# A change to a kernel

A Trainium2 kernel in raw Bass. Each change is traced through the code before it is run; then its result is given, and at the end why.

## The inputs

From the reference program:

~~~python
kernel_name = 'mk_recurrent_d1_jaxref_r8_c5c083'
~~~

The reference program's inputs, by name, type and shape:

~~~text
L0_attn_query: float32 [16, 256, 128]
L0_attn_W_qkv: float32 [384, 128]
L0_attn_b_qkv: float32 [384]
L0_attn_W_out: float32 [128, 128]
L0_attn_b_out: float32 [128]
L0_attn_weight_q: float32 [16, 3, 8]
L0_attn_weight_v: float32 [16, 3, 8]
L0_ffn_gate_W: float32 [128, 8]
L0_ffn_gate_b: float32 [8]
L0_ffn_W1: float32 [8, 128, 256]
L0_ffn_b1: float32 [8, 256]
L0_ffn_W2: float32 [8, 256, 128]
L0_ffn_b2: float32 [8, 128]
L0_ffn_ln_gamma: float32 [128]
L0_ffn_ln_beta: float32 [128]
~~~

## The kernel

This version passes the check below. Parts that the changes do not touch are left out, as marked.

~~~python
from contextlib import ExitStack
import numpy as np
import concourse.bass as bass
from concourse import mybir
F32 = mybir.dt.float32
BF16 = mybir.dt.bfloat16
I32 = mybir.dt.int32
U32 = mybir.dt.uint32
ALU = mybir.AluOpType
ACT = mybir.ActivationFunctionType
AX_X = mybir.AxisListType.X
P = 128
E = 8
H = 256
TOKENS = 16 * 256
TILES = TOKENS // P
GT = 8
GROUPS = TILES // GT
ST = 4
STEPS = TILES // ST
K = 2
REG = TOKENS + P
ROWS = (E + 1) * REG
EXPERT_TILES = TILES - 1 + E
RING = 8
UNROLL = 8
NORM_V = (5, 2, 2, 2)
BEFORE = 4
BETWEEN = 5
WARM = (14, 4, 0)
POOL_GATES = (0, 2, 4)
GATE_N = 64
GATE_FROM = 6
LN_GROUPS = ((0, 1), (1, 2), (2, GROUPS))
PAIR = 2
TABLE = 48
W1_COLS = H + 2
ROW1 = P + 4
ROW2 = 2 * P + 2
NOWHERE = 1.0e6
EPS = 1e-5
# ... lines 42 to 56 left out
LEVELS = ((0, 16), (16, 32), (32, 64), (64, 128))
def consts():
    pad1 = np.zeros((P, ROW1), np.float32)
    pad1[:, P] = pad1[:, P + 3] = NOWHERE
    pad2 = np.zeros((P, ROW2), np.float32)
    pad2[:, 2 * P + 1] = NOWHERE
    p, t = np.arange(P), np.arange(TILES)
    line = np.concatenate([np.arange(E), np.tile(np.arange(E) * REG, K),
                           np.tril(np.ones((E, E))).ravel(), np.arange(EXPERT_TILES)]).astype(np.float32)
    square = {"identity": np.eye(P), "haar": haar_matrix(), "before": np.triu(np.ones((P, P)), 1),
              "tok": t[None, :] * P + p[:, None], "lines": np.tile(line, (P, 1))}
    return {"consts": np.concatenate([np.asarray(v, np.float32) for v in square.values()], axis=1),
            "haar_t": np.ascontiguousarray(haar_matrix().T), "pad1": pad1, "pad2": pad2}
def build(nc, io, out):
    ctx = ExitStack()
    with ctx:
        def sb(name, shape, dt=F32):
            return ctx.enter_context(nc.sbuf_tensor(name, shape, dt))
        def sem(name):
            return ctx.enter_context(nc.semaphore(name))
        rows1_dram = nc.dram_tensor("rows1", [ROWS, ROW1], F32).ap()
        rows2_dram = nc.dram_tensor("rows2", [ROWS, ROW2], F32).ap()
        z_dram = nc.dram_tensor("z_by_token", [TOKENS, P], F32).ap()
        b2_dram = nc.dram_tensor("b2_parts", [3, E, P], BF16).ap()
        wq, wv, wo = (sb(n, [P, P]) for n in ("wq", "wv", "wo"))
        vectors_bc = sb("vectors_bc", [P, 3 * P])
        bo_bc, gamma_bc, beta_bc = (vectors_bc[:, n * P:(n + 1) * P] for n in range(3))
        gw = sb("gw", [P, GATE_N])
        gb_bc = sb("gb_bc", [P, E])
# ... lines 86 to 88 left out
        before = sb("before_sb", [P, P], BF16)
        ones = sb("ones", [P, P], BF16)
        LINE = E + K * E + E * E + EXPERT_TILES
# ... lines 92 to 98 left out
        iota_t = lines[:, E + K * E + E * E:]
        pad1, pad2 = sb("pad1_sb", [P, ROW1]), sb("pad2_sb", [P, ROW2])
        eps_col = sb("eps_col", [P, 1])
        warm = sb("warm", [P, 1])
        w2 = sb("w2_sb", [P, E * 2 * P])
# ... lines 104 to 111 left out
        rows = [sb(f"rows_{b}", [P, GT, ROW1]) for b in range(GROUPS)]
        slot1 = [sb(f"slot1_{b}", [P, GT], I32) for b in range(GROUPS)]
        stats = sb("stats", [P, TILES, 6])
        moments = sb("moments", [P, TILES, 2])
        dev = sb("dev", [P, TILES])
        rstd = sb("rstd", [P, TILES])
        shift = sb("shift", [P, TILES])
        xt = [sb(f"xt_{u}", [P, ST * P]) for u in range(2)]
# ... lines 120 to 126 left out
        total = sb("total", [P, GT])
        places = sb("places", [P, GT, K * E])
        chosen = sb("chosen", [P, GT, K, E])
        slots = sb("slots", [P, GT, K])
        carry = sb("carry", [P, K * E])
        qw = [sb(f"qw_{b}", [P, ST * P]) for b in range(2)]
        prod = [sb(f"prod_{b}", [P, ST * P]) for b in range(2)]
        y_sb = [sb(f"y_sb_{b}", [P, ST * P]) for b in range(2)]
        counts = sb("counts", [1, K * E])
        counts_i = sb("counts_i", [1, K * E], I32)
        n_tiles = sb("n_tiles", [1, K * E])
        tri = sb("tri", [1, K, E, E])
        ends = sb("ends", [1, K, E])
        past = sb("past", [1, K, EXPERT_TILES, E])
        past_n = sb("past_n", [1, K, EXPERT_TILES, E])
        t_expert = sb("t_expert", [1, K, EXPERT_TILES])
        t_start = sb("t_start", [1, K, EXPERT_TILES])
        t_row = sb("t_row", [1, K, EXPERT_TILES])
        table_row = sb("table_row", [1, K * TABLE], I32)
        table_expert = sb("table_expert", [1, K * TABLE], I32)
        pad_at = sb("pad_at", [1, K * E], I32)
        row_in = [sb(f"row_in_{j}", [P, ROW2]) for j in range(RING)]
        row_out = [sb(f"row_out_{j}", [P, ROW2]) for j in range(RING)]
        place = [sb(f"place_{j}", [P, 1], I32) for j in range(RING)]
        et = [sb(f"et_{b}", [P, P]) for b in range(2)]
        hid = [sb(f"hid_{b}", [P, 2 * P]) for b in range(2)]
        res = [sb(f"res_{b}", [P, P]) for b in range(2)]
        cent = [sb(f"cent_{b}", [P, P]) for b in range(4)]
        st2 = [sb(f"st2_{b}", [P, 6]) for b in range(2)]
        mv2 = [sb(f"mv2_{b}", [P, 2]) for b in range(2)]
        std2 = [sb(f"std2_{b}", [P, 1]) for b in range(2)]
        rstd2 = [sb(f"rstd2_{b}", [P, 1]) for b in range(2)]
        z = sb("z", [P, TILES * P])
        bank = [ctx.enter_context(nc.psum_tensor(f"bank{i}", [P, 512], F32)) for i in range(8)]
        ps_x, ps_lg, ps_rk, ps_q, ps_v, ps_y, ps_s = bank[0:2], bank[2], bank[3], bank[4], bank[5], bank[6], bank[7]
        ps_t, ps_h, ps_o = bank[0:2], bank[2:4], bank[4:6]
        x_in = [sem(f"x_in_{g}") for g in range(GROUPS + 1)]
        const_in = sem("const_in")
        att_in = sem("att_in")
        late_in = sem("late_in")
        b_in = sem("b_in")
        zeroed = sem("zeroed")
        set_up = sem("set_up")
        b_parts = sem("b_parts")
        b_stored = sem("b_stored")
        b_loaded = sem("b_loaded")
        stats_done = sem("stats_done")
        moments_done = sem("moments_done")
        dev_done = sem("dev_done")
        rstd_done = sem("rstd_done")
        shift_done = sem("shift_done")
        xn_done = sem("xn_done")
        xn_act = sem("xn_act")
# ... lines 180 to 197 left out
        meta_done = sem("meta_done")
        sent = [sem(f"sent_{b}") for b in range(GROUPS)]
        hx_psum = sem("hx_psum")
        hx_sbuf = sem("hx_sbuf")
# ... lines 202 to 205 left out
        y_psum = sem("y_psum")
        y_sbuf = sem("y_sbuf")
        s_psum = sem("s_psum")
        s_sbuf = sem("s_sbuf")
        table_step = sem("table_step")
        table_done = sem("table_done")
        pads_known = sem("pads_known")
        pads1 = sem("pads1")
        pads2 = sem("pads2")
        class Pass:
            def __init__(self, k):
                self.k = k
                self.rows_in = [sem(f"p{k}_rows_in_{j}") for j in range(RING)]
                self.sent = [sem(f"p{k}_sent_{j}") for j in range(RING)]
                self.et_psum = sem(f"p{k}_et_psum")
                self.et_sbuf = sem(f"p{k}_et_sbuf")
                self.hid_psum = sem(f"p{k}_hid_psum")
                self.hid_sbuf = sem(f"p{k}_hid_sbuf")
                self.o_psum = sem(f"p{k}_o_psum")
                self.o_read = sem(f"p{k}_o_read")
                self.row_done = sem(f"p{k}_row_done")
                self.row_read = self.row_done if k == 0 else sem(f"p{k}_row_read")
                self.scattering = sem(f"p{k}_scattering")
                if k == 1:
                    self.stats = sem(f"p{k}_stats")
                    self.moments = sem(f"p{k}_moments")
                    self.std = sem(f"p{k}_std")
                    self.rstd = sem(f"p{k}_rstd")
                    self.cent = sem(f"p{k}_cent")
        passes = [Pass(0), Pass(1)]
        def tail_order():
            gated_steps = 0
            for n in range(BETWEEN, STEPS + 1):
                yield "attention", n
                while n >= GATE_FROM and gated_steps < min(2 * (n - GATE_FROM + 1), n):
                    yield "gate", gated_steps
                    gated_steps += 1
            for n in range(gated_steps, STEPS):
                yield "gate", n
        z_in = [sem(f"z_in_{n}") for n in range(STEPS)]
        silu_done = sem("silu_done")
        gated = [sem(f"gated_{n}") for n in range(STEPS)]
        out_stored = sem("out_stored")
        query_v = io["query"].rearrange("b l d -> (b l) d").rearrange("(t p) d -> p t d", p=P)
        out_v = out.rearrange("b l d -> (b l) d").rearrange("(t p) d -> p t d", p=P)
        z_v = z_dram.rearrange("(t p) d -> p t d", p=P)
        def cols(ap, t, n=1):
            return ap[:, t * P:(t + n) * P]
        def by_tile(ap, n):
            return ap.rearrange("p (t c) -> p t c", t=n)
        def entries(eng, table, k, first, n):
            top = (E - 1) if table is table_expert else E * REG
            width = E if table is pad_at else TABLE
            _, values = nc.values_load_multi_w_load_instructions(
                table[0:1, bass.ds(first + k * width, n)], engines=[eng.engine], min_val=0, max_val=top,
                skip_runtime_bounds_check_because="VectorE clamps every entry to this range")
            return values
        def fill(eng, k, dst, pad, done):
            for at in entries(eng, pad_at, k, 0, E):
                eng.dma_start(dst[bass.ds(at, P), :], pad[:, :]).then_inc(done, 16)
        def tiles(eng, first, end, step, table=None, k=0, ahead=0):
            def turn(t0, i, n):
                loaded = []
                def entry(j):
                    if not loaded:
                        loaded.extend(entries(eng, table, k, t0 + ahead, n))
                    return loaded[j]
                for j in range(n):
                    step(t0 + j, i + (first + j) // RING, (first + j) % RING, lambda j=j: entry(j))
            loops = (end - first) // UNROLL
            with eng.Fori(0, loops) as i:
                turn(i * UNROLL + first, i * (UNROLL // RING), UNROLL)
            rest = first + loops * UNROLL
            if rest < end:
                turn(rest, loops * (UNROLL // RING), end - rest)
        def haar_beside(n):
            return {0: (GROUPS, GROUPS + 1), 1: (GROUPS + 2,), 2: (GROUPS + 3,)}.get(n, ())
        def gate_step(eng, n):
            eng.wait_ge(silu_done, n + 1)
            eng.wait_ge(s_sbuf, n + 1)
            eng.tensor_tensor(cols(z, n * ST, ST), cols(z, n * ST, ST), cols(s, n * ST, ST), ALU.mult)\
                .then_inc(gated[n], 1)
            eng.wait_ge(gated[n], 1)
            eng.tensor_tensor(cols(z, n * ST, ST), cols(z, n * ST, ST), cols(x, n * ST, ST), ALU.add)\
                .then_inc(gated[n], 1)
        block = ctx.enter_context(nc.Block())
        @block.sync
        def _(sp):
            for u in range(2):
                sp.dma_start(by_tile(cols(x, u * ST, ST), ST), query_v[:, u * ST:(u + 1) * ST, :]).then_inc(x_in[u], 16)
            for g in range(1, GROUPS):
                sp.dma_start(by_tile(cols(x, g * GT, GT), GT), query_v[:, g * GT:(g + 1) * GT, :])\
                    .then_inc(x_in[g + 1], 16)
            loads = [(wq[:, :], io["wq_t"]), (wv[:, :], io["wv_t"]), (wo[:, :], io["wo_t"]),
                     (haar_t[:, :], io["haar_t"]), (att_cols[:, :], io["att_cols"]),
                     (vectors_bc[:, :], io["vectors"].rearrange("(a n) -> a n", a=1).to_broadcast([P, 3 * P]))]
            for dst, src in loads:
# ... lines 303 to 322 left out
            fill(sp, 1, rows2_dram, pad2, pads2)
            for ps in passes:
                src, width = (rows1_dram, ROW1) if ps.k == 0 else (rows2_dram, ROW2)
                def load_rows(t, turn, j, row):
                    sp.dma_start(row_in[j][:, 0:width], src[bass.ds(row, P), :]).then_inc(ps.rows_in[j], 16)
                sp.wait_ge(table_done, ps.k + 1)
                first = entries(sp, table_row, ps.k, 0, RING)
                if ps.k == 0:
                    for g in range(GROUPS):
                        sp.wait_ge(sent[g], 16 * GT)
                    sp.wait_ge(pads1, 16 * (E + 1))
                else:
                    for j in range(RING):
                        sp.wait_ge(passes[0].sent[j], 16 * len(range(j, EXPERT_TILES, RING)))
                    sp.wait_ge(pads2, 16 * (E + 1))
                    sp.wait_ge(passes[0].row_read, EXPERT_TILES)
                for t, row in enumerate(first):
                    load_rows(t, 0, t, row)
                def step(t, turn, j, row):
                    row = row()
                    sp.wait_ge(ps.row_read, t - RING + 1)
                    load_rows(t, turn, j, row)
                tiles(sp, RING, EXPERT_TILES, step, table_row, ps.k)
            for j in range(RING):
                sp.wait_ge(passes[1].sent[j], 16 * len(range(j, EXPERT_TILES, RING)))
            for n in range(STEPS):
                sp.dma_start(by_tile(cols(z, n * ST, ST), ST), z_v[:, n * ST:(n + 1) * ST, :]).then_inc(z_in[n], 16)
# ... lines 350 to 355 left out
        def _(pool):
            pool.memset(b2[:, :].bitcast(I32), 0).then_inc(zeroed, 1)
            pool.memset(ones[:, :], 1.0).then_inc(zeroed, 1)
            pool.memset(gw[:, :], 0.0).then_inc(zeroed, 1)
            pool.memset(eps_col[:, :], EPS).then_inc(zeroed, 1)
            for g in range(GROUPS):
                pool.wait_ge(meta_done, g + 1)
                for t in range(GT):
                    pool.indirect_dma_start(
                        out=rows1_dram[:, :], out_offset=bass.IndirectOffsetOnAxis(ap=slot1[g][:, t:t + 1], axis=0),
                        in_=rows[g][:, t, :], in_offset=None,
                        bounds_check=ROWS - 1, oob_is_err=False).then_inc(sent[g], 16)
            for ps in passes:
                dst, width, last = (rows2_dram, ROW2, ROWS - 1) if ps.k == 0 else (z_dram, P, TOKENS - 1)
                def step(t, turn, j, _):
                    pool.wait_ge(ps.row_done, t + 1)
                    pool.sem_inc(ps.scattering, 1)
                    pool.indirect_dma_start(
                        out=dst[:, :], out_offset=bass.IndirectOffsetOnAxis(ap=place[j][:, 0:1], axis=0),
                        in_=row_out[j][:, 0:width], in_offset=None,
                        bounds_check=last, oob_is_err=False).then_inc(ps.sent[j], 16)
                tiles(pool, 0, EXPERT_TILES, step)
            for n in POOL_GATES:
                gate_step(pool, n)
        @block.tensor
        def _(pe):
            def transposes(g):
                for u in range(2):
                    if g > u + 1:
                        pe.wait_ge(hx_sbuf, g - 1 - (g - u) % 2)
                    for t in range(ST):
                        at = ST * u + t
                        if at < NORM_V[g]:
                            pe.wait_ge(xn_done, sum(NORM_V[:g]) + at + 1)
                        else:
                            pe.wait_ge(xn_act, GT * g + at + 1 - sum(NORM_V[:g + 1]))
                        mm = pe.transpose(cols(ps_x[u], t), rows[g][:, ST * u + t, 0:P], ident[:, :])
                    mm.then_inc(xt_psum, 1)
            def gate(g):
                if g:
                    pe.wait_ge(logits_sbuf, g)
                for u in range(2):
                    pe.wait_ge(xt_sbuf, 2 * g + u + 1)
                    for t in range(ST):
                        at = (ST * u + t) * GATE_N
                        mm = pe.matmul(ps_lg[:, at:at + GATE_N], cols(xt[u], t), gw[:, :], start=True, stop=True)
                mm.then_inc(logits_psum, 1)
            def haar_coefs(n):
                if n < GROUPS:
                    pe.wait_ge(xt_sbuf, 2 * min(n + 1, GROUPS - 1) + n % 2 + 1)
                if n >= 2:
                    pe.wait_ge(hx_sbuf, n - 1)
                for t in range(ST):
                    at = ST * n + t
                    mm = pe.matmul(cols(ps_x[n % 2], t), rows[at // GT][:, at % GT, 0:P], haar[:, :],
                                   start=True, stop=True)
                mm.then_inc(hx_psum, 1)
# ... lines 413 to 429 left out
            def q_of(n):
                if n:
                    pe.wait_ge(qw_done, n)
                pe.wait_ge(hx_sbuf, n + 1)
                pe.matmul(ps_q[:, :], wq[:, :], hx[n][:, :], start=True, stop=True).then_inc(q_psum, 1)
            def v_of(n):
                if n:
                    pe.wait_ge(prod_done, n)
                pe.matmul(ps_v[:, :], wv[:, :], hx[n][:, :], start=True, stop=True).then_inc(v_psum, 1)
            def y_of(n):
                pe.wait_ge(prod_done, n + 1)
                if n:
                    pe.wait_ge(y_sbuf, n)
                for t in range(ST):
                    mm = pe.matmul(cols(ps_y, t), cols(prod[n % 2], t), wo[:, :], start=True, stop=True)
                mm.then_inc(y_psum, 1)
            def s_of(n):
                pe.wait_ge(y_sbuf, n + 1)
                if n:
                    pe.wait_ge(s_sbuf, n)
                pe.matmul(ps_s[:, :], haar_t[:, :], y_sb[n % 2][:, :], start=True, stop=True).then_inc(s_psum, 1)
            def attention(n):
                if 0 < n < STEPS:
                    q_of(n)
                if n:
                    y_of(n - 1)
                if n < STEPS:
                    v_of(n)
                if n:
                    s_of(n - 1)
                for later in haar_beside(n):
                    haar_coefs(later)
            def keep_warm(n):
                for _ in range(n):
                    pe.matmul(ps_s[:, :], ones[:, :], ones[:, None, :].to_broadcast([P, 4, P]), start=True, stop=True)
# ... lines 465 to 487 left out
            for ps in passes:
                def turn_rows(turn, j):
                    pe.wait_ge(ps.rows_in[j], 16 * (turn + 1))
                    pe.transpose(ps_t[j % 2][:, 0:P], row_in[j][:, 0:P], ident[:, :]).then_inc(ps.et_psum, 1)
                def layer1(t, j):
                    pe.wait_ge(ps.et_sbuf, t + 1)
                    for c in range(2):
                        mm = pe.matmul(cols(ps_h[j % 2], c), cols(w1[j % 4], c), et[j % 2][:, :], start=True, stop=True)
                    mm.then_inc(ps.hid_psum, 1)
                def layer2(t, j, expert, fresh=False):
                    pe.wait_ge(ps.hid_sbuf, t + 1)
                    if not fresh:
                        pe.wait_ge(ps.o_read, t - 1)
                    o = ps_o[j % 2][:, 0:P]
                    for c in range(2):
                        pe.matmul(o, cols(hid[j % 2], c), w2[:, bass.ds(expert * 2 * P + c * P, P)],
                                  start=(c == 0), stop=False)
                    pe.matmul(o, ones[:, :], b2[:, bass.ds(expert * P, P)],
                              start=False, stop=True).then_inc(ps.o_psum, 1)
                if ps.k == 1:
                    pe.wait_ge(passes[0].o_read, EXPERT_TILES)
                    for n in range(BEFORE, BETWEEN):
                        attention(n)
# ... lines 511 to 515 left out
                turn_rows(0, 2)
                pe.wait_ge(prod_done, BEFORE if ps.k == 0 else BETWEEN)
                for t in range(1, 3):
                    layer1(t, t)
                    turn_rows(0, t + 2)
                    layer2(t - 1, t - 1, first[t - 1], fresh=True)
                def step(t, turn, j, expert, ahead=True):
                    layer1(t, j)
                    if ahead:
                        turn_rows(turn + (j + 2) // RING, (j + 2) % RING)
                    layer2(t - 1, (j - 1) % RING, expert())
# ... lines 527 to 532 left out
                layer2(t, t % RING, left[-1])
            pe.wait_ge(passes[1].o_read, EXPERT_TILES)
            for n in range(BETWEEN, STEPS + 1):
                attention(n)
        @block.scalar
        def _(act):
# ... lines 539 to 543 left out
            act.wait_ge(zeroed, 4)
            act.activation(warm[:, :], eps_col[:, 0:1], ACT.Sqrt)
            def deviations(n):
                act.wait_ge(moments_done, LN_GROUPS[n][1])
                t = slice(GT * LN_GROUPS[n][0], GT * LN_GROUPS[n][1])
                act.activation(dev[:, t], moments[:, t, 1], ACT.Sqrt, bias=eps_col[:, 0:1]).then_inc(dev_done, 1)
            def normalize(g):
                act.wait_ge(shift_done, [first < g + 1 for first, _ in LN_GROUPS].count(True))
                for t in range(NORM_V[g], GT):
                    at = GT * g + t
                    act.activation(rows[g][:, t, 0:P], cols(x, at), ACT.Identity,
                                   bias=shift[:, at:at + 1], scale=rstd[:, at:at + 1]).then_inc(xn_act, 1)
            def xt_copy(g):
                for u in range(2):
                    act.wait_ge(xt_psum, 2 * g + u + 1)
                    if g:
                        act.wait_ge(logits_psum, g)
                    act.activation(xt[u][:, :], ps_x[u][:, :], ACT.Copy).then_inc(xt_sbuf, 1)
            def hx_copy(n):
                act.wait_ge(hx_psum, n + 1)
                act.activation(hx[n][:, :], ps_x[n % 2][:, :], ACT.Copy).then_inc(hx_sbuf, 1)
            def exps(g):
                act.wait_ge(shifted_done, g + 1)
                if g:
                    act.wait_ge(weight1_done, 2 * g)
                act.activation(expd[:, :, :], shifted[:, :, :], ACT.Exp).then_inc(exp_done, 1)
            def qw_of(n):
# ... lines 571 to 574 left out
                for k, (a, b) in enumerate(LEVELS):
                    if k == 0:
                        ins = act.activation(dst[:, :, a:b], src[:, :, a:b], ACT.Identity,
                                             bias=att_scale[:, 0:1], scale=att_scale[:, 2:3])
                    elif k < 3:
                        ins = act.activation(dst[:, :, a:b], src[:, :, a:b], ACT.Copy, scale=att_scale[:, 2 + k:3 + k])
                    else:
                        ins = act.activation(dst[:, :, a:b], src[:, :, a:b], ACT.Copy)
                ins.then_inc(qw_done, 1)
            def y_copy(n):
                act.wait_ge(y_psum, n + 1)
                if n >= 2:
                    act.wait_ge(s_psum, n - 1)
                act.activation(y_sb[n % 2][:, :], ps_y[:, :], ACT.Copy).then_inc(y_sbuf, 1)
            def attention(n):
                if n < STEPS:
                    qw_of(n)
                if n:
                    y_copy(n - 1)
                for later in haar_beside(n):
                    hx_copy(later)
# ... lines 596 to 598 left out
            deviations(1)
            act.activation(warm[:, :], eps_col[:, 0:1], ACT.Exp)
            normalize(1)
            exps(0)
            xt_copy(1)
            deviations(2)
            act.activation(warm[:, :], eps_col[:, 0:1], ACT.Exp)
            hx_copy(0)
            for g in range(2, GROUPS):
# ... lines 608 to 610 left out
                hx_copy(g - 1)
            exps(GROUPS - 1)
            hx_copy(GROUPS - 1)
            act.wait_ge(set_up, 4)
            for n in range(BEFORE):
                attention(n)
            act.wait_ge(late_in, 16 * 5)
            act.wait_ge(table_done, 1)
            for ps in passes:
                def turned(t, j, expert):
                    act.activation(w1[j % 4][:, :], w1_all[:, bass.ds(expert * W1_COLS, W1_COLS)], ACT.Copy)
                    act.wait_ge(ps.et_psum, t + 1)
                    act.activation(et[j % 2][:, :], ps_t[j % 2][:, 0:P], ACT.Copy).then_inc(ps.et_sbuf, 1)
                def relu(t, j, fresh=False):
                    act.wait_ge(ps.hid_psum, t + 1)
                    if not fresh:
                        act.wait_ge(ps.o_psum, t - 1)
                    for c in range(2):
                        ins = act.activation(cols(hid[j % 2], c), cols(ps_h[j % 2], c), ACT.Relu,
                                             bias=w1[j % 4][:, H + c:H + c + 1])
                    ins.then_inc(ps.hid_sbuf, 1)
                def deviation(t, j, fresh=False):
                    act.wait_ge(ps.moments, t + 1)
                    if not fresh:
                        act.wait_ge(ps.rstd, t - 1)
                    act.activation(std2[j % 2][:, :], mv2[j % 2][:, 1:2], ACT.Sqrt, bias=eps_col[:, 0:1])\
                        .then_inc(ps.std, 1)
                if ps.k == 1:
                    act.activation(warm[:, :], eps_col[:, 0:1], ACT.Sqrt)
                    for n in range(BEFORE, BETWEEN):
                        attention(n)
                    act.wait_ge(table_done, 2)
                first = entries(act, table_expert, ps.k, 0, 6)
                turned(0, 0, first[0])
                turned(1, 1, first[1])
                for t in range(4):
                    relu(t, t, fresh=t < 2)
                    turned(t + 2, t + 2, first[t + 2])
                    if ps.k == 1 and t >= 2:
                        deviation(t - 2, t - 2, fresh=True)
                def step(t, turn, j, expert):
                    relu(t, j)
                    if expert is not None:
                        turned(t + 2, (j + 2) % RING, expert())
                    if ps.k == 1:
                        deviation(t - 2, (j - 2) % RING)
                tiles(act, 4, EXPERT_TILES - 2, step, table_expert, ps.k, ahead=2)
                for t in range(EXPERT_TILES - 2, EXPERT_TILES):
                    step(t, t // RING, t % RING, None)
                if ps.k == 1:
                    for t in range(EXPERT_TILES - 2, EXPERT_TILES):
                        deviation(t, t % RING)
            for what, n in tail_order():
                if what == "attention":
                    attention(n)
                    if n == BETWEEN:
                        act.activation(warm[:, :], eps_col[:, 0:1], ACT.Silu)
                else:
                    act.wait_ge(z_in[n], 16)
                    act.activation(cols(z, n * ST, ST), cols(z, n * ST, ST), ACT.Silu).then_inc(silu_done, 1)
        @block.vector
        def _(dve):
            def moments_of(g):
                dve.wait_ge(x_in[g + 1 if g else 0], 16)
                for t in range(GT * g, GT * g + GT):
                    if t == ST:
                        dve.wait_ge(x_in[1], 16)
                    ins = dve.bn_stats(stats[:, t, :], cols(x, t))
                ins.then_inc(stats_done, 1)
                dve.wait_ge(stats_done, g + 1)
                for t in range(GT * g, GT * g + GT):
                    ins = dve.bn_aggr(moments[:, t, :], stats[:, t, :])
                ins.then_inc(moments_done, 1)
            def rstd_of(n):
                t = slice(GT * LN_GROUPS[n][0], GT * LN_GROUPS[n][1])
                dve.wait_ge(dev_done, n + 1)
                dve.reciprocal(rstd[:, t], dev[:, t]).then_inc(rstd_done, 1)
                dve.wait_ge(rstd_done, n + 1)
                dve.scalar_tensor_tensor(shift[:, t], moments[:, t, 0], -1.0, rstd[:, t], ALU.mult, ALU.mult)\
                    .then_inc(shift_done, 1)
            def normalize(g):
                for t in range(NORM_V[g]):
                    at = GT * g + t
                    dve.tensor_scalar(rows[g][:, t, 0:P], cols(x, at), moments[:, at, 0:1],
                                      rstd[:, at:at + 1], ALU.subtract, ALU.mult).then_inc(xn_done, 1)
            def route(g):
                dve.wait_ge(logits_psum, g + 1)
                dve.tensor_tensor(logits[:, :, :], ps_lg[:, :].rearrange("p (t e) -> p t e", t=GT)[:, :, 0:E],
                                  gb_bc[:, None, :].to_broadcast([P, GT, E]), ALU.add).then_inc(logits_sbuf, 1)
                dve.wait_ge(logits_sbuf, g + 1)
                for t in range(GT):
# ... lines 702 to 714 left out
                dve.tensor_tensor(onehot[:, :, :, :],
                                  iota_e[:, None, None, :].to_broadcast([P, GT, K, E]),
                                  top_at[:, :, 0:K][:, :, :, None].to_broadcast([P, GT, K, E]), ALU.is_equal)\
                    .then_inc(onehot_done, 1)
            def weights(g):
                dve.wait_ge(exp_done, g + 1)
                dve.tensor_reduce(total[:, :], expd[:, :, 0:E], AX_X, ALU.add).then_inc(total_done, 1)
                dve.wait_ge(total_done, g + 1)
                dve.reciprocal(rows[g][:, :, P + 1], total[:, :]).then_inc(weight1_done, 1)
                dve.wait_ge(weight1_done, 2 * g + 1)
                dve.tensor_tensor(rows[g][:, :, P + 2], expd[:, :, E], rows[g][:, :, P + 1], ALU.mult)\
                    .then_inc(weight1_done, 1)
            def place_rows(g):
                dve.wait_ge(rank_psum, g + 1)
                n = K * E
                dve.tensor_tensor(places[:, :, :], ps_rk[:, 0:GT * n].rearrange("p (t n) -> p t n", t=GT),
                                  carry[:, None, :].to_broadcast([P, GT, n]), ALU.add).then_inc(places_done, 1)
                dve.wait_ge(places_done, g + 1)
                dve.tensor_tensor(carry[:, :], carry[:, :], ps_rk[:, GT * n:GT * n + n], ALU.add)\
# ... lines 734 to 742 left out
            def attention(n):
                if n < STEPS:
                    dve.wait_ge(v_psum, n + 1)
                    dve.wait_ge(qw_done, n + 1)
                    if n >= 2:
                        dve.wait_ge(y_psum, n - 1)
                    v, q, o = (by_tile(a[:, :], ST) for a in (ps_v, qw[n % 2], prod[n % 2]))
                    b = LEVELS[0][1]
                    dve.scalar_tensor_tensor(o[:, :, 0:b], v[:, :, 0:b], att_scale[:, 1:2], q[:, :, 0:b],
                                             ALU.add, ALU.mult)
                    dve.tensor_tensor(o[:, :, b:P], v[:, :, b:P], q[:, :, b:P], ALU.mult).then_inc(prod_done, 1)
                if n:
                    dve.wait_ge(s_psum, n)
                    dve.tensor_tensor(by_tile(cols(s, (n - 1) * ST, ST), ST), by_tile(ps_s[:, :], ST),
                                      bo_bc[:, None, :].to_broadcast([P, ST, P]), ALU.add).then_inc(s_sbuf, 1)
            table_steps = [0]
            def table_next(ins):
                table_steps[0] += 1
                ins.then_inc(table_step, 1)
                dve.wait_ge(table_step, table_steps[0])
            def pad_places():
                dve.wait_ge(carry_done, GROUPS)
                dve.tensor_copy(pad_at[0:1, :], carry[0:1, :]).then_inc(pads_known, 1)
            def tile_counts():
                table_next(dve.tensor_tensor(counts[:, :], carry[0:1, :], region[0:1, :], ALU.subtract))
                table_next(dve.tensor_scalar(counts_i[:, :], counts[:, :], float(P - 1), None, ALU.add))
                table_next(dve.tensor_scalar(counts_i[:, :], counts_i[:, :], 7, None, ALU.logical_shift_right))
                table_next(dve.tensor_copy(n_tiles[:, :], counts_i[:, :]))
                for k in range(K):
                    nt = n_tiles[:, k * E:(k + 1) * E]
                    table_next(dve.tensor_tensor(tri[:, k, :, :], tril[0:1, :].rearrange("a (i j) -> a i j", i=E),
                                                 nt[:, None, :].to_broadcast([1, E, E]), ALU.mult))
                    table_next(dve.tensor_reduce(ends[:, k, :], tri[:, k, :, :], AX_X, ALU.add))
            def tile_table(k):
                shape = [1, EXPERT_TILES, E]
                nt = n_tiles[:, k * E:(k + 1) * E]
                it = iota_t[0:1, :]
                table_next(dve.tensor_tensor(past[:, k], it[:, :, None].to_broadcast(shape),
                                             ends[:, k:k + 1, :].to_broadcast(shape), ALU.is_ge))
                dve.tensor_reduce(t_expert[:, k, :], past[:, k], AX_X, ALU.add)
                table_next(dve.tensor_tensor(past_n[:, k], past[:, k], nt[:, None, :].to_broadcast(shape), ALU.mult))
                table_next(dve.tensor_reduce(t_start[:, k, :], past_n[:, k], AX_X, ALU.add))
                table_next(dve.scalar_tensor_tensor(t_row[:, k, :], t_expert[:, k, :], float(REG // P), it,
                                                    ALU.mult, ALU.add))
                table_next(dve.tensor_tensor(t_row[:, k, :], t_row[:, k, :], t_start[:, k, :], ALU.subtract))
                at = slice(k * TABLE, k * TABLE + EXPERT_TILES)
                dve.tensor_scalar(table_row[:, at], t_row[:, k, :], float(P), float(E * REG), ALU.mult, ALU.min)
                dve.tensor_scalar(table_expert[:, at], t_expert[:, k, :], float(E - 1), None, ALU.min)\
                    .then_inc(table_done, 1)
            def set_up_attention():
                dve.wait_ge(att_in, 16 * 6)
                dve.tensor_tensor(att_scale[:, 2:5], att_cols[:, 2:5], att_cols[:, 5:8], ALU.mult).then_inc(set_up, 1)
                dve.tensor_scalar(att_scale[:, 1:2], att_cols[:, 1:2], 8 * C1 ** 3, None, ALU.mult)\
                    .then_inc(set_up, 1)
                dve.wait_ge(set_up, 3)
                dve.scalar_tensor_tensor(att_scale[:, 0:1], att_cols[:, 0:1], 8 * C1 ** 3, att_scale[:, 2:3],
                                         ALU.mult, ALU.mult).then_inc(set_up, 1)
# ... lines 800 to 842 left out
            tile_table(1)
            ps = passes[0]
            def step1(t, turn, j, _=None, fresh=False):
                a, b = row_in[j], row_out[j]
                if not fresh:
                    dve.wait_ge(ps.sent[j], 16 * turn)
                dve.wait_ge(ps.o_psum, t + 1)
                dve.tensor_copy(place[j][:, :], a[:, P:P + 1])
                eo = ps_o[j % 2][:, 0:P]
                dve.scalar_tensor_tensor(b[:, 0:P], eo, 0.5, a[:, 0:P], ALU.mult, ALU.add)
                dve.scalar_tensor_tensor(b[:, P:2 * P], eo, a[:, P + 1:P + 2], a[:, 0:P], ALU.mult, ALU.add)\
                    .then_inc(ps.o_read, 1)
                dve.tensor_copy(b[:, 2 * P:2 * P + 2], a[:, P + 2:P + 4]).then_inc(ps.row_read, 1)
            for t in range(RING):
                step1(t, 0, t, fresh=True)
            tiles(dve, RING, EXPERT_TILES, step1)
            for n in range(BEFORE, BETWEEN):
                attention(n)
            ps2 = passes[1]
            def mix(t, j):
                c = j % 2
                dve.wait_ge(ps2.o_psum, t + 1)
                dve.scalar_tensor_tensor(res[c][:, :], ps_o[c][:, 0:P], row_in[j][:, 2 * P:2 * P + 1],
                                         row_in[j][:, P:2 * P], ALU.mult, ALU.add).then_inc(ps2.o_read, 1)
            def statistics(t, j):
                dve.wait_ge(ps2.o_read, t + 1)
                dve.bn_stats(st2[j % 2][:, :], res[j % 2][:, :]).then_inc(ps2.stats, 1)
            def spread(t, j):
                dve.bn_aggr(mv2[j % 2][:, :], st2[j % 2][:, :]).then_inc(ps2.moments, 1)
            def centre(t, j):
                dve.wait_ge(ps2.moments, t + 1)
                dve.scalar_tensor_tensor(cent[j % 4][:, :], res[j % 2][:, :], mv2[j % 2][:, 0:1], gamma_bc[:, :],
                                         ALU.subtract, ALU.mult).then_inc(ps2.cent, 1)
            def invert(t, j):
                dve.wait_ge(ps2.std, t + 1)
                dve.reciprocal(rstd2[j % 2][:, :], std2[j % 2][:, :]).then_inc(ps2.rstd, 1)
            def finish(t, j):
                dve.wait_ge(ps2.cent, t + 1)
                dve.wait_ge(ps2.rstd, t + 1)
                dve.scalar_tensor_tensor(row_out[j][:, 0:P], cent[j % 4][:, :], rstd2[j % 2][:, 0:1],
                                         beta_bc[:, :], ALU.mult, ALU.add).then_inc(ps2.row_done, 1)
            def token(t, turn, j, fresh):
                if fresh:
                    dve.wait_ge(passes[0].sent[j], 16 * len(range(j, EXPERT_TILES, RING)))
                else:
                    dve.wait_ge(ps2.sent[j], 16 * turn)
                dve.tensor_copy(place[j][:, :], row_in[j][:, 2 * P + 1:2 * P + 2]).then_inc(ps2.row_read, 1)
            def step2(t, turn, j, _=None, fresh=False, behind=2):
                j1, j2 = (j - 1) % RING, (j - 2) % RING
                mix(t, j)
                if behind > 1:
                    invert(t - 2, j2)
                if behind > 0:
                    centre(t - 1, j1)
                statistics(t, j)
                if behind > 1:
                    finish(t - 2, j2)
                dve.wait_ge(ps2.stats, t + 1)
                token(t, turn, j, fresh)
                spread(t, j)
            for t in range(RING):
                step2(t, 0, t, fresh=True, behind=min(t, 2))
            tiles(dve, RING, EXPERT_TILES, step2)
            t = EXPERT_TILES
            centre(t - 1, (t - 1) % RING)
            for n in (t - 2, t - 1):
                invert(n, n % RING)
                finish(n, n % RING)
            for what, n in tail_order():
                if what == "attention":
                    attention(n)
                elif n not in POOL_GATES:
                    gate_step(dve, n)
def kernel(L0_attn_query, L0_attn_W_qkv, L0_attn_b_qkv, L0_attn_W_out, L0_attn_b_out, L0_attn_weight_q,
           L0_attn_weight_v, L0_ffn_gate_W, L0_ffn_gate_b, L0_ffn_W1, L0_ffn_b1, L0_ffn_W2, L0_ffn_b2,
           L0_ffn_ln_gamma, L0_ffn_ln_beta):
    import concourse.bacc as bacc
    from concourse.bass_utils import run_bass_kernel_spmd
    a = np.asarray
    wqkv, bqkv = a(L0_attn_W_qkv), a(L0_attn_b_qkv)
    arrays = {
        "query": a(L0_attn_query),
        "wq_t": wqkv[0:P].T, "wv_t": wqkv[2 * P:3 * P].T, "wo_t": a(L0_attn_W_out).T,
        "att_cols": np.concatenate([bqkv[0:P, None], bqkv[2 * P:3 * P, None],
                                    a(L0_attn_weight_q).transpose(0, 2, 1).reshape(P, 3),
                                    a(L0_attn_weight_v).transpose(0, 2, 1).reshape(P, 3)], axis=1),
        "vectors": np.concatenate([a(L0_attn_b_out), a(L0_ffn_ln_gamma), a(L0_ffn_ln_beta)]),
        "gate_w": a(L0_ffn_gate_W), "gate_b": a(L0_ffn_gate_b),
        "w1": a(L0_ffn_W1), "w2": a(L0_ffn_W2),
# ... lines 932 to 934 left out
    arrays = {n: np.ascontiguousarray(v) for n, v in arrays.items()}
    nc = bacc.Bacc("TRN2", target_bir_lowering=False, num_devices=1)
    io = {n: nc.dram_tensor(f"in_{n}", v.shape, mybir.dt.from_np(v.dtype), kind="ExternalInput").ap()
          for n, v in arrays.items()}
    out = nc.dram_tensor("out", (16, 256, P), F32, kind="ExternalOutput").ap()
    build(nc, io, out)
    r = run_bass_kernel_spmd(nc, [{f"in_{n}": v for n, v in arrays.items()}], core_ids=[0])
    return r.results[0]["out"]
~~~

## The check

Each version is built for the chip and then run in the instruction-level simulator with its race detector on. The run must end, and the outputs must be finite and agree with the reference within bounds. A version can fail by a data race, a semaphore race, a deadlock, NaN or inf, wrong values, a read of memory that it has not written, or a refusal by the build. The simulator fills memory that was never written with NaN and refuses most reads of bytes that still belong to an earlier tile.

## Change 1, to the kernel above

~~~diff
--- before.py
+++ after.py
@@ -145,17 +145,19 @@
         table_row = sb("table_row", [1, K * TABLE], I32)
         table_expert = sb("table_expert", [1, K * TABLE], I32)
         pad_at = sb("pad_at", [1, K * E], I32)
-        row_in = [sb(f"row_in_{j}", [P, ROW2]) for j in range(RING)]
+        row_ring = sb("row_ring", [P, RING, ROW2])
+        row_in = [row_ring[:, j, :] for j in range(RING)]
         row_out = [sb(f"row_out_{j}", [P, ROW2]) for j in range(RING)]
-        place = [sb(f"place_{j}", [P, 1], I32) for j in range(RING)]
+        places_ring = sb("places_ring", [P, RING], I32)
+        place = [places_ring[:, j:j + 1] for j in range(RING)]
         et = [sb(f"et_{b}", [P, P]) for b in range(2)]
         hid = [sb(f"hid_{b}", [P, 2 * P]) for b in range(2)]
         res = [sb(f"res_{b}", [P, P]) for b in range(2)]
         cent = [sb(f"cent_{b}", [P, P]) for b in range(4)]
         st2 = [sb(f"st2_{b}", [P, 6]) for b in range(2)]
-        mv2 = [sb(f"mv2_{b}", [P, 2]) for b in range(2)]
-        std2 = [sb(f"std2_{b}", [P, 1]) for b in range(2)]
-        rstd2 = [sb(f"rstd2_{b}", [P, 1]) for b in range(2)]
+        mv2 = [sb(f"mv2_{b}", [P, 2]) for b in range(4)]
+        std2 = sb("std2", [P, 4])
+        rstd2 = sb("rstd2", [P, 4])
         z = sb("z", [P, TILES * P])
         bank = [ctx.enter_context(nc.psum_tensor(f"bank{i}", [P, 512], F32)) for i in range(8)]
         ps_x, ps_lg, ps_rk, ps_q, ps_v, ps_y, ps_s = bank[0:2], bank[2], bank[3], bank[4], bank[5], bank[6], bank[7]
@@ -224,7 +226,7 @@
                 self.o_psum = sem(f"p{k}_o_psum")
                 self.o_read = sem(f"p{k}_o_read")
                 self.row_done = sem(f"p{k}_row_done")
-                self.row_read = self.row_done if k == 0 else sem(f"p{k}_row_read")
+                self.row_read = self.row_done if k == 0 else self.o_read
                 self.scattering = sem(f"p{k}_scattering")
                 if k == 1:
                     self.stats = sem(f"p{k}_stats")
@@ -232,6 +234,7 @@
                     self.std = sem(f"p{k}_std")
                     self.rstd = sem(f"p{k}_rstd")
                     self.cent = sem(f"p{k}_cent")
+                    self.known = sem(f"p{k}_known")
         passes = [Pass(0), Pass(1)]
         def tail_order():
             gated_steps = 0
@@ -278,6 +281,8 @@
             rest = first + loops * UNROLL
             if rest < end:
                 turn(rest, loops * (UNROLL // RING), end - rest)
+        def pairs_of(turn, j):
+            return turn * (RING // 2) + j // 2
         def haar_beside(n):
             return {0: (GROUPS, GROUPS + 1), 1: (GROUPS + 2,), 2: (GROUPS + 3,)}.get(n, ())
         def gate_step(eng, n):
@@ -629,11 +634,11 @@
                         ins = act.activation(cols(hid[j % 2], c), cols(ps_h[j % 2], c), ACT.Relu,
                                              bias=w1[j % 4][:, H + c:H + c + 1])
                     ins.then_inc(ps.hid_sbuf, 1)
-                def deviation(t, j, fresh=False):
+                def deviation(t, j, pairs):
                     act.wait_ge(ps.moments, t + 1)
-                    if not fresh:
-                        act.wait_ge(ps.rstd, t - 1)
-                    act.activation(std2[j % 2][:, :], mv2[j % 2][:, 1:2], ACT.Sqrt, bias=eps_col[:, 0:1])\
+                    if pairs is not None:
+                        act.wait_ge(ps.rstd, pairs)
+                    act.activation(std2[:, j % 4:j % 4 + 1], mv2[j % 4][:, 1:2], ACT.Sqrt, bias=eps_col[:, 0:1])\
                         .then_inc(ps.std, 1)
                 if ps.k == 1:
                     act.activation(warm[:, :], eps_col[:, 0:1], ACT.Sqrt)
@@ -647,19 +652,20 @@
                     relu(t, t, fresh=t < 2)
                     turned(t + 2, t + 2, first[t + 2])
                     if ps.k == 1 and t >= 2:
-                        deviation(t - 2, t - 2, fresh=True)
+                        deviation(t - 2, t - 2, None)
                 def step(t, turn, j, expert):
                     relu(t, j)
                     if expert is not None:
                         turned(t + 2, (j + 2) % RING, expert())
                     if ps.k == 1:
-                        deviation(t - 2, (j - 2) % RING)
+                        n = (j - 2) % RING
+                        deviation(t - 2, n, None if isinstance(t, int) and t < 6 else pairs_of(turn - (j < 2), n) - 1)
                 tiles(act, 4, EXPERT_TILES - 2, step, table_expert, ps.k, ahead=2)
                 for t in range(EXPERT_TILES - 2, EXPERT_TILES):
                     step(t, t // RING, t % RING, None)
                 if ps.k == 1:
                     for t in range(EXPERT_TILES - 2, EXPERT_TILES):
-                        deviation(t, t % RING)
+                        deviation(t, t % RING, t // 2 - 1)
             for what, n in tail_order():
                 if what == "attention":
                     attention(n)
@@ -861,53 +867,59 @@
             ps2 = passes[1]
             def mix(t, j):
                 c = j % 2
-                dve.wait_ge(ps2.o_psum, t + 1)
                 dve.scalar_tensor_tensor(res[c][:, :], ps_o[c][:, 0:P], row_in[j][:, 2 * P:2 * P + 1],
                                          row_in[j][:, P:2 * P], ALU.mult, ALU.add).then_inc(ps2.o_read, 1)
             def statistics(t, j):
                 dve.wait_ge(ps2.o_read, t + 1)
                 dve.bn_stats(st2[j % 2][:, :], res[j % 2][:, :]).then_inc(ps2.stats, 1)
             def spread(t, j):
-                dve.bn_aggr(mv2[j % 2][:, :], st2[j % 2][:, :]).then_inc(ps2.moments, 1)
+                dve.bn_aggr(mv2[j % 4][:, :], st2[j % 2][:, :]).then_inc(ps2.moments, 1)
             def centre(t, j):
                 dve.wait_ge(ps2.moments, t + 1)
-                dve.scalar_tensor_tensor(cent[j % 4][:, :], res[j % 2][:, :], mv2[j % 2][:, 0:1], gamma_bc[:, :],
+                dve.scalar_tensor_tensor(cent[j % 4][:, :], res[j % 2][:, :], mv2[j % 4][:, 0:1], gamma_bc[:, :],
                                          ALU.subtract, ALU.mult).then_inc(ps2.cent, 1)
-            def invert(t, j):
-                dve.wait_ge(ps2.std, t + 1)
-                dve.reciprocal(rstd2[j % 2][:, :], std2[j % 2][:, :]).then_inc(ps2.rstd, 1)
-            def finish(t, j):
+            def invert(j, n=2):
+                dve.reciprocal(rstd2[:, j % 4:j % 4 + n], std2[:, j % 4:j % 4 + n]).then_inc(ps2.rstd, 1)
+            def finish(t, j, pairs):
                 dve.wait_ge(ps2.cent, t + 1)
-                dve.wait_ge(ps2.rstd, t + 1)
-                dve.scalar_tensor_tensor(row_out[j][:, 0:P], cent[j % 4][:, :], rstd2[j % 2][:, 0:1],
+                dve.wait_ge(ps2.rstd, pairs + 1)
+                dve.scalar_tensor_tensor(row_out[j][:, 0:P], cent[j % 4][:, :], rstd2[:, j % 4:j % 4 + 1],
                                          beta_bc[:, :], ALU.mult, ALU.add).then_inc(ps2.row_done, 1)
-            def token(t, turn, j, fresh):
-                if fresh:
-                    dve.wait_ge(passes[0].sent[j], 16 * len(range(j, EXPERT_TILES, RING)))
-                else:
-                    dve.wait_ge(ps2.sent[j], 16 * turn)
-                dve.tensor_copy(place[j][:, :], row_in[j][:, 2 * P + 1:2 * P + 2]).then_inc(ps2.row_read, 1)
-            def step2(t, turn, j, _=None, fresh=False, behind=2):
-                j1, j2 = (j - 1) % RING, (j - 2) % RING
+            def tokens(turn, j, fresh, n=2):
+                for slot in range(j, j + n):
+                    if fresh:
+                        dve.wait_ge(passes[0].sent[slot], 16 * len(range(slot, EXPERT_TILES, RING)))
+                    else:
+                        dve.wait_ge(ps2.sent[slot], 16 * turn)
+                dve.tensor_copy(places_ring[:, j:j + n], row_ring[:, j:j + n, 2 * P + 1])
+            def step2(t, turn, j, _=None, fresh=False, behind=3):
+                dve.wait_ge(ps2.o_psum, t + 1)
+                if j % 2 == 0:
+                    tokens(turn, j, fresh, 1 if isinstance(t, int) and t == EXPERT_TILES - 1 else 2)
                 mix(t, j)
-                if behind > 1:
-                    invert(t - 2, j2)
+                j1, j3 = (j - 1) % RING, (j - 3) % RING
+                if behind > 2 and j % 2:
+                    dve.wait_ge(ps2.std, t - 1)
+                    invert(j3)
                 if behind > 0:
                     centre(t - 1, j1)
                 statistics(t, j)
-                if behind > 1:
-                    finish(t - 2, j2)
+                if behind > 2:
+                    finish(t - 3, j3, pairs_of(turn - (j < 3), j3))
                 dve.wait_ge(ps2.stats, t + 1)
-                token(t, turn, j, fresh)
+                dve.sem_inc(ps2.known, 1)
                 spread(t, j)
             for t in range(RING):
-                step2(t, 0, t, fresh=True, behind=min(t, 2))
+                step2(t, 0, t, fresh=True, behind=min(t, 3))
             tiles(dve, RING, EXPERT_TILES, step2)
             t = EXPERT_TILES
             centre(t - 1, (t - 1) % RING)
-            for n in (t - 2, t - 1):
-                invert(n, n % RING)
-                finish(n, n % RING)
+            for first in (t - 3, t - 1):
+                n = min(2, t - first)
+                dve.wait_ge(ps2.std, first + n)
+                invert(first % RING, n)
+                for m in range(first, first + n):
+                    finish(m, m % RING, first // 2)
             for what, n in tail_order():
                 if what == "attention":
                     attention(n)
~~~

### Trace

1. Hunks in order.
 - `row_in` becomes slices of `row_ring` [128, 8, 258], and `place` becomes columns of `places_ring` [128, 8]. `mv2` goes from 2 to 4 buffers; `std2` and `rstd2` become [128, 4].
 - Pass 1's `row_read` is now `o_read`; a `known` semaphore and `pairs_of` are added.
 - ScalarE `deviation` uses column `j % 4` and waits on `rstd` counted in pairs.
 - VectorE: the `o_psum` wait moves from `mix` to `step2`. `token` becomes `tokens`, two slots on even steps. `invert` handles two columns on odd steps. `finish` runs three rows behind. `sem_inc(known)` and a new epilogue are added.

2. Constants. TILES = 32, so EXPERT_TILES = 39. VectorE's `tiles` starts at 8: three trips of 8, then ints 32..38 with turn = 3 + 1 = 4. ScalarE's `tiles` covers 4..36: four trips, then int 36. Its final steps 37 and 38 are ints.

3. Storage. `row_ring[:, j, :]` is a [128, 258] view, and every later use slices two axes. `place[j][:, 0:1]` is a one-column int32 view with a row pitch of 8, the same kind of offset operand as `slot1[g][:, t:t+1]`. Growth is a few tens of bytes per partition, so no sum is needed. One semaphore is dropped and one added.

4. New copy: `dve.tensor_copy(places_ring[:, j:j + n], row_ring[:, j:j + n, 2 * P + 1])`. Both sides are [128, n], SBUF to SBUF, fp32 to int32. The values are tokens or NOWHERE = 1e6, exact below 2^24. j is even, so j + 2 ≤ 8. For t = 38, j = 6, the int test gives n = 1, so nonexistent row 39 is not read.

5. Is row t+1 loaded when step t copies its token? VectorE waits only for `o_psum >= t + 1`. The PE step issues `layer1(t)`, the transpose of row t+2, then `layer2(t-1)`. Hence `layer2(t)` follows the transpose of row t+3, which waited on that slot's `rows_in`. In the prologue `layer2(0)` follows `turn_rows(0, 3)`, and matmuls complete in program order. For t = 36, row 37 was transposed earlier still. The chain SP load, PE wait, `o_psum`, VectorE wait therefore covers row t+1.

6. Can SP overwrite a slot too soon now that `row_read` is `o_read`? The reload for row t waits for t-7, that is, `mix(t-8)` complete. Readers of that slot are the PE transpose (before `o_psum`), the token copy (same step before `mix`, or one step earlier) and `mix` itself. VectorE's queue is strict FIFO, and `mix` carries the increment, so it is the last reader. Pass 0's rows are covered by SP's `passes[0].row_read` wait of 39.

7. Place and output slots. At even t, `tokens` waits `ps2.sent` ≥ 16*turn for slots j and j+1. The later scatter is that of row t-7, which needs `finish(t-7)`; step t-1 had already run `finish(t-4)`. So the wait can be met. No next scatter of the slot can be in flight, because its `finish` is still ahead, so the full count identifies completed scatters. `row_out` of row t is written at step t+3, after that same wait. In the fresh turn, SP had required all `passes[0].sent` before loading pass 1, so those waits are met too. Pool reads `place[j]` after `row_done`, attached to a VectorE instruction queued behind the copy.

8. `std2` and `invert`. Odd step s waits `std >= s - 1`, giving deviations 0..s-2, and inverts rows s-3 and s-2. Step 3 takes columns 0,1; step 5 columns 2,3; step 7 columns 0,1. The start `j3 % 4` is 0 or 2, so the width of two fits.

9. Could ScalarE overwrite a column not yet inverted? Row t needs (t-4)//2 + 1 = t//2 - 1 inverts.
 - At ScalarE step 4, inside the loop, t is symbolic, so `None` is not chosen: the value is 0*4 + 2//2 - 1 = 0, right for row 2.
 - Step 8 (j = 0, turn 1): n = 6, value 0*4 + 3 - 1 = 2, right for row 6. Step 10: 4 - 1 = 3 for row 8.
 - Step 36: 16 + 1 - 1 = 16 for row 34. Step 38: 16 + 2 - 1 = 17 for row 36.
 - The last two, rows 37 and 38, wait for 17 and 18.
 All match. Subtracting `(j < 2)` subtracts 0 or 1.

10. `mv2`. `spread(t+4)` overwrites what `deviation(t)` reads. If t+4 is odd, that step waited `std` ≥ t+3. If it is even, the step before waited ≥ t+2, which includes row t. First case: step 4 overwrites `mv2[0]`, and step 3 waited `std` ≥ 2. `centre(t)` ran at step t+1, and `finish(t)` at step t+3 waits for `cent` ≥ t+1, before `spread(t+4)`.

11. `finish(t-3)`. At step 3, pairs 0, wait `rstd` ≥ 1, just produced. At step 4, row 1, pair 0, already met. At loop step 8 (j = 0, turn 1): j3 = 5, pairs 2, wait 3; inverts at 3, 5, 7 give 3. At step 11: j3 = 0, pairs 4, wait 5, and that step's invert is the fifth. `rstd2` columns rewritten at step s belonged to rows s-7 and s-6, finished at s-4 and s-3. `cent` has four buffers: step s writes that of row s-1, whose old row s-5 finished at step s-2.

12. Read-after-write on VectorE: the Trainium skill warns (VectorE page) that the pipeline drain does not protect it. `statistics` waits `o_read`, `spread` follows the `stats` wait, `centre` waits `moments`, and `finish` waits `cent` and `rstd`. Each is kept. `sem_inc(known)` sits between the stats wait and `spread`; nothing waits on it, so its early firing has no effect. `res[t%2]` is rewritten by `mix(t)` after `centre(t-2)`, which precedes the awaited `stats` of t-1.

13. Deadlock question: odd step s waits for `deviation(s-2)`, in ScalarE step s. VectorE got there through `o_psum >= s + 1`, which needed `relu(s)`. After it, `turned(s+2)` needs `et_psum` s+3, already issued by PE before `layer2(s)`. The deviation then needs `moments` ≥ s-1, from step s-2, and `rstd` ≥ (s-3)/2 - 1, while (s-3)/2 inverts exist. For s = 37: 16 needed, 17 present. No cycle. `relu(s+1)` waits on nothing that VectorE withholds at this point.

14. Epilogue. Steps 3..37 make 18 inverts, rows 0..35, and step 38 finishes row 35. `deviation(38)` needs 18, met. Then `first` = 36: wait `std` ≥ 38, invert columns 0,1, finish 36 and 37 with `rstd` ≥ 19. `first` = 38: n = 1, wait 39, column 2, finish 38 with ≥ 20. `row_done` reaches 39, so Pool and SP's final `sent` waits complete.

15. Weighing. The left-out parts do not decide the changed path. The riskiest new access is the token read of row t+1 at step t without its own load wait; `layer2(t)` being issued after `turn_rows` for row t+3 closes it. The next is column reuse in `std2`, closed by the wait of t//2 - 1. The forecast is a pass, with residual risk in details of symbolic expressions.

Verdict before the run: it passes the check (chance of passing: 90 in 100).

### Result

The version passed the check.

## Why change 1 passed

A near version failed with a data race:

~~~text
RaceCondition: Single-core race (core 0)
WRITE(mv2_0) without proper synchronization with prior op READ(mv2_0) which is Activation instruction #248, but this WRITE is only synchronized with Activation instructions through #245.
Prior Instruction I-2874 : ACT Activation wait:S[p1_moments]>=1 out=[dt.float32@std2_set:[[4, 128], [1, 1]]] in=[dt.float32@mv2_0_set+1:[[2, 128], [1, 1]], dt.float32@eps_col_set:[[1, 128], [1, 1]], 1, 0] func=ActivationFunctionType.Sqrt  update:S[p1_std]++1
Current Instruction I-3720 : DVE BNStatsAggregate out=[dt.float32@mv2_0_set:[[2, 128], [1, 2]]] in=[dt.float32@st2_0_set:[[6, 128], [1, 6]]]  update:S[p1_moments]++1
~~~

From that version to this one:

~~~diff
--- before.py
+++ after.py
@@ -156,5 +156,5 @@
         cent = [sb(f"cent_{b}", [P, P]) for b in range(4)]
         st2 = [sb(f"st2_{b}", [P, 6]) for b in range(2)]
-        mv2 = [sb(f"mv2_{b}", [P, 2]) for b in range(2)]
+        mv2 = [sb(f"mv2_{b}", [P, 2]) for b in range(4)]
         std2 = sb("std2", [P, 4])
         rstd2 = sb("rstd2", [P, 4])
@@ -639,5 +639,5 @@
                     if pairs is not None:
                         act.wait_ge(ps.rstd, pairs)
-                    act.activation(std2[:, j % 4:j % 4 + 1], mv2[j % 2][:, 1:2], ACT.Sqrt, bias=eps_col[:, 0:1])\
+                    act.activation(std2[:, j % 4:j % 4 + 1], mv2[j % 4][:, 1:2], ACT.Sqrt, bias=eps_col[:, 0:1])\
                         .then_inc(ps.std, 1)
                 if ps.k == 1:
@@ -874,8 +874,8 @@
                 dve.bn_stats(st2[j % 2][:, :], res[j % 2][:, :]).then_inc(ps2.stats, 1)
             def spread(t, j):
-                dve.bn_aggr(mv2[j % 2][:, :], st2[j % 2][:, :]).then_inc(ps2.moments, 1)
+                dve.bn_aggr(mv2[j % 4][:, :], st2[j % 2][:, :]).then_inc(ps2.moments, 1)
             def centre(t, j):
                 dve.wait_ge(ps2.moments, t + 1)
-                dve.scalar_tensor_tensor(cent[j % 4][:, :], res[j % 2][:, :], mv2[j % 2][:, 0:1], gamma_bc[:, :],
+                dve.scalar_tensor_tensor(cent[j % 4][:, :], res[j % 2][:, :], mv2[j % 4][:, 0:1], gamma_bc[:, :],
                                          ALU.subtract, ALU.mult).then_inc(ps2.cent, 1)
             def invert(j, n=2):
~~~

The change removes the per-step `dve.wait_ge(ps2.std, t + 1)` that stood in `invert`. In the kernel before it, step s waited for `std` ≥ s-1, so the deviation of row s-2 was complete before `spread(s)`, and two `mv2` buffers sufficed. Now only odd steps wait, with `dve.wait_ge(ps2.std, t - 1)`. Before an even step s, the last wait was for s-2, which covers rows 0 to s-3.

With two buffers, `spread(s)` overwrites row s-2, which an even step leaves uncovered. With `mv2[j % 4]` over four buffers it overwrites row s-4, which is covered on both parities: even steps cover up to s-3, odd steps up to s-2.

The near version kept two buffers. Its message names the pair: the Activation that waits for `p1_moments` ≥ 1 and reads `mv2_0` is row 0's deviation, and a BNStatsAggregate writes `mv2_0`. That write is likely `spread(2)`, since no `std` wait comes before step 3. The differing lines are exactly the `mv2` count and its indices.

The rule, from the code and the message: the writer must be synchronized with the other engine's last read of the buffer, for instance by a wait that covers it or by a chain of waits through other engines. No chip run is shown.

The trace in hindsight. The forecast was right. Step 10 decided it: for `spread(t+4)` it took both parities and found `std` ≥ t+3 or ≥ t+2, each including row t, with step 4 after step 3's wait for 2. That is the spot where the near version broke, though step 15 ranked the token read and `std2` as riskier. The recounts of steps 9, 11, 13 and 14 hold: 16, 17 and 18 inverts awaited, 18 inverts in the steps, then `rstd` ≥ 19 and ≥ 20 in the epilogue. The pass settles in the simulator the doubt over symbolic expressions in step 15; the chip was not run.

To carry over. When a cross-engine wait is moved from every step to every second step, recount for both parities which rows the last wait covers, and check every buffer whose reuse that wait protected, not only the ones the batched instruction touches.
